# A change to a kernel

A Trainium2 kernel in raw Bass. Each change is traced through the code before it is run; then its result is given, and at the end why.

## The inputs

The reference program's inputs, by name, type and shape:

~~~text
x: float32 [2048, 64]
adj: int32 [2048, 2048]
L0_gnn_W: float32 [64, 64]
L0_gnn_a: float32 [128, 1]
L1_gnn_W: float32 [64, 64]
L1_gnn_a: float32 [128, 1]
L2_gnn_W: float32 [2, 64, 64]
L2_gnn_lin_w: float32 [2, 128, 32]
L2_gnn_lin_b: float32 [2, 32]
L2_gnn_attn: float32 [2, 32, 1]
L2_gnn_mlp_w: float32 [192, 64]
L2_gnn_mlp_b: float32 [64]
L3_gnn_w_k: float32 [64, 8]
L3_gnn_w_q: float32 [64, 8]
~~~

## The kernel

This version passes the check below. Parts that the changes do not touch are left out, as marked.

~~~python
import math
from contextlib import ExitStack
import concourse.bass as bass
from concourse import mybir
P = 128
N = 2048
F = 64
NB = N // P
CH = 1024
NCH = N // CH
CB = CH // P
HB = CB // 2
BANK = 512
U = 4
GAT = 4
EMB = 8
# ... lines 17 to 21 left out
SPAN = WIN * EXPS * 128 * (1 - 2.0 ** -12)
SLOPE = 0.2
PARTS = 3
KR = PARTS * PARTS * EMB
# ... lines 26 to 32 stand in the diff
    _at += _width
WIDTH = _at
def program(nc, xT_d, cst_d, adjT_d, out_d):
    f32, bf16, f8 = mybir.dt.float32, mybir.dt.bfloat16, mybir.dt.float8e4
# ... lines 37 to 39 left out
    with ctx:
        def sb(name, shape, dt=f32):
            return ctx.enter_context(nc.sbuf_tensor(name, shape, dt))
        def ps(name, shape):
            return ctx.enter_context(nc.psum_tensor(name, shape, f32))
        def sem(name):
            return ctx.enter_context(nc.semaphore(name))
# ... lines 47 to 53 left out
        wB = sb("wB", [P, N])
        aB = sb("aB", [P, N])
        KQ = wB[:].bitcast(bf16).rearrange("p (c t n) -> p c t n", c=NCH, t=2)
        accf = aB
        rowsum = aB[:].rearrange("p (c n) -> p c n", c=NCH)
        row3 = sb("row3", [PARTS, CH], bf16)
# ... lines 60 to 63 left out
        ident, center, pick = const("ident"), const("center"), const("pick")
        wt = const("wt").rearrange("p (l f) -> p l f", l=GAT)
        mw = const("mw").rearrange("p (t f) -> p t f", t=3)
        wkq, mb, win = const("wkq"), const("mb"), const("win")
        wTt = const("wTt")[0:F].rearrange("p (l k) -> p l k", l=GAT)
        av = const("av")[0:F].rearrange("p (l t) -> p l t", l=GAT)
# ... lines 70 to 73 left out
        ones3 = sb("ones3", [PARTS, P], bf16)
        onesf = sb("onesf", [P, F])
        onef2 = sb("onef2", [2, P])
        c16 = sb("c16", [P, P])
        mhalf = sb("mhalf", [P, CB])
        lnS = sb("lnS", [P, 1])
        cb = sb("cb", [P, 2])
        x = sb("x", [P, NCH, BANK])
        xq = sb("xq", [P, NCH, BANK])
        hq = sb("hq", [P, NCH, BANK])
        g = sb("g", [P, NCH, BANK])
        h0 = sb("h0", [P, NCH, BANK])
# ... lines 86 to 92 stand in the diff
        sq = sb("sq", [P, NCH, BANK])
        Wh = [sb(f"Wh{k}", [P, NB, F]) for k in range(2)]
        level = sb("level", [P, NB, WIN], bf16)
# ... lines 96 to 110 left out
        wS = sb("wS", [P, CB])
        r1 = sb("r1", [P, CB])
        r2 = sb("r2", [P, CB])
        w3 = sb("w3", [P, NB, PARTS], bf16)
        kq = sb("kq", [P, CB, 2, EMB])
        kqr = sb("kqr", [P, CB, 2, EMB])
        parts = sb("parts", [P, CB, 2, PARTS, EMB], bf16)
        Kst = sb("Kst", [P, CB, KPAD], bf16)
        Qst = sb("Qst", [P, CB, KPAD], bf16)
        vm = sb("vm", [P, CB])
        m3 = sb("m3", [P, CB, PARTS], bf16)
        seed = sb("seed", [P, 2])
        cg = h0
# ... lines 124 to 126 left out
        X = [ps(f"X{k}", [P, CH]) for k in range(2)]
        PROD = [ps(f"PROD{k}", [P, BANK]) for k in range(2)]
        S = ps("S", [P, BANK])
        M = ps("M", [P, BANK])
        EA = [M, S]
        EB = PROD
# ... lines 133 to 148 left out
        h_ready = sem("h_ready")
        var_psum = sem("var_psum")
        var_ready = sem("var_ready")
        r_ready = sem("r_ready")
# ... lines 153 to 157 left out
        wB_psum = sem("wB_psum")
        wB_ready = sem("wB_ready")
# ... lines 160 to 162 left out
        vext_ready = sem("vext_ready")
        vrow_psum = sem("vrow_psum")
# ... lines 165 to 171 left out
        nv_ready = sem("nv_ready")
        x_written = sem("x_written")
        x_masked = sem("x_masked")
# ... lines 175 to 181 stand in the diff
        c2_psum = sem("c2_psum")
        cg_ready = sem("cg_ready")
        sq2_ready = sem("sq2_ready")
# ... lines 185 to 205 left out
        block = ctx.enter_context(nc.Block())
        N_C = 7
        def blocks(c, hh):
            return slice(CB * c + HB * hh, CB * c + HB * (hh + 1))
        def bank(c, hh):
            return (EA, EB)[hh][c]
        def feat(hh):
            return slice(F * hh, F * (hh + 1))
        def cols(c):
            return slice(c * CH, (c + 1) * CH)
        def half_cols(c, hh):
            return slice(c * CH + hh * BANK, c * CH + (hh + 1) * BANK)
# ... lines 218 to 230 left out
        def _(pool):
            pool.memset(onesf[:], 1.0).then_inc(consts, 1)
            pool.memset(mhalf[:], -0.5).then_inc(consts, 1)
            pool.memset(ones3[:], 1.0).then_inc(consts, 1)
# ... lines 235 to 240 left out
            def inverse_root(dst, src):
                n_root[0] += 1
                pool.wait_ge(var_ready, n_root[0])
                pool.tensor_tensor(dst, src, mhalf[:], ALU.pow).then_inc(r_ready, 1)
            def below_one(c):
                pool.tensor_scalar(xq[:, c, :], x[:, c, :], -1.0, None, ALU.add).then_inc(xq_ready, 1)
            def mix_terms(c):
                pool.wait_ge(h0_ready, c + 1)
                pool.tensor_scalar(hq[:, c, :], h0[:, c, :], SLOPE, None, ALU.mult).then_inc(hq_ready, 1)
                pool.tensor_scalar(xq[:, c, :], h0[:, c, :], SLOPE, -(1 - SLOPE), ALU.mult, ALU.add).then_inc(xq_ready, 1)
            def part_of(t, c):
                return t[:, CB * c:CB * (c + 1)]
# ... lines 253 to 260 left out
                        pool.wait_ge(x_new, c + 1)
                        below_one(c)
            for c in range(NCH):
# ... lines 264 to 270 stand in the diff
            act.dma_start(cst[:], cst_d).then_inc(ld_c, 16)
            act.wait_ge(consts, N_C)
            def square(n):
                act.wait_ge(d_psum, n + 1)
                act.activation(sq[:, n % 2, :], EA[n % 2][:], ACT.Square).then_inc(sq_ready, 1)
            def w_row(n):
                act.wait_ge(wrow_psum, n + 1)
                act.activation(row3[:], EB[n % 2][:].bitcast(bf16)[0:PARTS, :], ACT.Copy).then_inc(wrow_ready, 1)
            def w_broadcast(n):
# ... lines 280 to 286 stand in the diff
                for c in range(NCH):
                    act.activation(aB[:, cols(c)], X[c][:], ACT.Identity, bias=nv[:, 1:2],
                                   scale=nv[:, 0:1]).then_inc(nv_ready, 1)
# ... lines 290 to 292 left out
                if t >= U:
                    act.wait_ge(p_free, (t - U) // 2 + 1)
                act.activation(prob[:, t % U, :], X[t % 2][:], ACT.Exp, bias=v2[l % 2][:, k:k + 1]).then_inc(p_ready, 1)
# ... lines 296 to 301 stand in the diff
                    ins = act.activation(eo[:], o[:], ACT.Exp)
                else:
                    ins = act.activation(eo[:], o[:], ACT.Exp, bias=lnS[:, 0:1])
                ins.then_inc(e_ready, 1)
            def centred_copy(c):
                act.wait_ge(c2_psum, c + 1)
                act.activation(cg[:, c, :], EB[c][:], ACT.Copy).then_inc(cg_ready, 1)
                act.activation(sq[:, c, :], EB[c][:], ACT.Square).then_inc(sq2_ready, 1)
            def kq_rows(c):
                act.wait_ge(kT_psum, c + 1)
                for t in range(2):
                    act.activation(KQ[0:KPAD, c, t, :], bank(c, t)[:].bitcast(bf16)[0:KPAD, :],
                                   ACT.Copy).then_inc(kT_ready, 1)
            for n in range(NCH):
                square(n)
            for n in range(NCH):
                w_row(n)
                w_broadcast(n)
            for b in range(NB):
                act.wait_ge(adj_ready, b + 1)
                act.activation(adj[:, b, :], nadj[:, b, :], ACT.Identity, bias=1.0,
# ... lines 323 to 354 stand in the diff
            kq_rows(1)
            def max_row(c):
                act.wait_ge(mrow_psum, c + 1)
                act.activation(KQ[KPAD:KPAD + PARTS, c, 0, :], (M, S)[c][:].bitcast(bf16)[0:PARTS, :],
                               ACT.Copy).then_inc(mrow_ready, 1)
# ... lines 360 to 363 left out
            def turned(n):
                act.wait_ge(zT_psum, n + 1)
                q, c = n // NCH, n % NCH
                new = Y[q % 2][:, CB * c:CB * (c + 1), :].rearrange("p (h b) f -> p b h f", h=2)
                act.activation(new, (S, M)[n % 2][:].rearrange("p (b h f) -> p b h f", b=HB, h=2),
                               ACT.Copy).then_inc(y_ready, 1)
# ... lines 370 to 380 left out
        def _(pe):
            pe.wait_ge(consts, N_C)
            pe.wait_ge(ld_c, 16)
            for l in range(2):
                for t in range(2):
                    pe.matmul(M[0:F, 2 * l + t:2 * l + t + 1], lwT[:, l, t * F:(t + 1) * F],
                              atv[:, l:l + 1], start=True, stop=True)
                last = pe.matmul(M[:, 8 + l:9 + l], lbv[:, l:l + 1].broadcast_to([32, P]), atv[:, l:l + 1],
# ... lines 389 to 391 left out
            for l in range(GAT):
                last = pe.matmul(M[:, 16 + 2 * l:18 + 2 * l], wTt[:, l, :], av[:, l, :], start=True, stop=True)
# ... lines 394 to 396 left out
            def centre(n):
                if n >= 2:
                    pe.wait_ge(x_new, n - 1)
                pe.matmul(EA[n % 2][:], center, x[:, n % 2, :], start=True, stop=True).then_inc(d_psum, 1)
            def column_sums(c, at):
                for b in range(CB):
                    hh, bb = b // HB, b % HB
                    last = pe.matmul(bank(c, hh)[:, at + bb:at + bb + 1], sq[feat(hh), c, bb * P:(bb + 1) * P],
                                     onesf[feat(hh), 0:1], start=True, stop=True)
# ... lines 406 to 410 left out
            def features(n):
                lf, c = n // 2, n % 2
                src = g if lf < 3 else h1
                if lf < 3:
                    pe.wait_ge(g_ready, n + 1)
                    pe.wait_ge(var_ready, n + 1)
                else:
                    pe.wait_ge(h_ready, c + 1)
                for b in range(CB):
                    hh, bb = b // HB, b % HB
                    last = pe.matmul(bank(c, hh)[:, bb * (F + 2):(bb + 1) * (F + 2)], src[feat(hh), c, bb * P:(bb + 1) * P],
                                     wt[feat(hh), lf, :], start=True, stop=True)
                last.then_inc(wh_psum, 1)
            def w_rows(n):
                c = n % 2
                pe.wait_ge(w3_ready, n + 1)
                for b in range(CB):
                    last = pe.transpose(EB[c][:].bitcast(bf16)[0:PARTS, b * P:(b + 1) * P], w3[:, CB * c + b, :], identb[:])
                last.then_inc(wrow_psum, 1)
            def w_broadcast(n):
# ... lines 431 to 437 stand in the diff
                for b in range(CB):
                    hh, bb = b // HB, b % HB
                    col = rr[:, CB * c + b:CB * c + b + 1].broadcast_to([P, F])
                    last = pe.matmul(EB[c][feat(hh), bb * P:(bb + 1) * P], col, ident, start=True, stop=True)
                last.then_inc(rb_psum, 1)
            def value_range(l):
                pe.wait_ge(vext_ready, l + 1)
                pe.transpose(M[0:2, 0:P], vext[:], ident).then_inc(vrow_psum, 1)
                pe.wait_ge(diag_ready, l + 1)
                pe.matmul(M[:, 0:2], onef2[:], diag2[:], start=True, stop=True).then_inc(range_psum, 1)
            def top_levels(l):
                pe.wait_ge(level_ready, l + 1)
                for jb in range(NB):
                    if l == 0:
                        pe.wait_ge(adj8_ready, jb + 1)
                    for q in range(4):
                        last = pe.matmul(M[WIN * q:WIN * (q + 1), :], level[:, jb, :],
                                         adj[:, jb, q * BANK:(q + 1) * BANK], start=jb == 0, stop=jb == NB - 1)
                last.then_inc(top_psum, 1)
                pe.wait_ge(code_ready, l + 1)
                for q in range(4):
                    rows = slice(WIN * q, WIN * (q + 1))
                    last = pe.matmul(X[q // 2][:, (q % 2) * BANK:(q % 2 + 1) * BANK], c16[rows, :], code[rows, :],
                                     start=True, stop=True)
                last.then_inc(nv_psum, 1)
            def mask(l, c, k):
                t = NB * (NCH * l + c) + k
                pe.wait_ge(x_written, t + 1)
                for hh in range(2):
                    last = pe.matmul(X[t % 2][:, hh * BANK:(hh + 1) * BANK], bigI[:], nadj[:, k, half_cols(c, hh)],
                                     start=False, stop=True, skip_group_check=True)
                last.then_inc(x_masked, 1)
            def products(l, c, k):
                t = NB * (NCH * l + c) + k
                pe.wait_ge(p_ready, t + 1)
                for hh in range(2):
                    pe.matmul(PROD[c][feat(hh), :], Wh[l % 2][:, k, :], prob[:, t % U, hh * BANK:(hh + 1) * BANK],
                              start=k == 0, stop=k == NB - 1)
            def sums(l, c, k):
                t = NB * (NCH * l + c) + k
                if k == 1 and t > 1:
                    pe.wait_ge(s_copied, NCH * l + c)
                for strip in range(4):
                    tile, hh = t - 1 + strip // 2, strip % 2
                    last = pe.matmul(S[32 * strip:32 * strip + 32, :], onesf[:, 0:32],
                                     prob[:, tile % U, hh * BANK:(hh + 1) * BANK], start=k == 1, stop=k == NB - 1)
# ... lines 484 to 496 stand in the diff
            def centre_mlp(c):
                pe.wait_ge(x_new, 2 * 2 + c + 1)
                pe.matmul(EA[c][:], center, x[:, c, :], start=True, stop=True).then_inc(d_psum, 1)
            def centre_again(c):
                pe.wait_ge(g_ready, 6 + c + 1)
                pe.wait_ge(var_ready, 6 + c + 1)
                pe.matmul(EB[c][:], center, g[:, c, :], start=True, stop=True).then_inc(c2_psum, 1)
            def keys(c):
                pe.wait_ge(cg_ready, c + 1)
                pe.wait_ge(sq2_ready, c + 1)
                column_sums(c, 0)
                for b in range(CB):
                    hh, bb = b // HB, b % HB
                    last = pe.matmul(bank(c, hh)[:, 16 + bb * 2 * EMB:16 + (bb + 1) * 2 * EMB],
                                     cg[feat(hh), c, bb * P:(bb + 1) * P], wkq[feat(hh), :], start=True, stop=True)
                last.then_inc(kq_psum, 1)
            def first_turn(c):
                for bb in range(HB):
                    last = pe.transpose(X[c][:, bb * P:(bb + 1) * P], cg[:, c, bb * P:(bb + 1) * P], ident)
                last.then_inc(y0_psum, 1)
            def key_rows(c):
                pe.wait_ge(kst_ready, c + 1)
                for t, st in enumerate((Kst, Qst)):
                    for b in range(CB):
                        last = pe.transpose(bank(c, t)[:].bitcast(bf16)[0:KPAD, b * P:(b + 1) * P], st[:, b, :], identb[:])
# ... lines 522 to 528 left out
            for n in range(NCH):
                features(n)
            for n in range(NCH):
# ... lines 532 to 595 stand in the diff
            pe.wait_ge(sq_ready, 8)
            pe.wait_ge(g_ready, 8)
            column_sums(1, 300).then_inc(var_psum, 1)
            centre_again(1)
            keys(1)
# ... lines 601 to 603 left out
            def score(s, c, jb, depth):
                for hh in range(2):
                    pe.matmul(X[s % 2][:, hh * BANK:(hh + 1) * BANK], bigI[:], nadj[:, jb, half_cols(c, hh)],
                              start=True, stop=False)
                for hh in range(2):
                    last = pe.matmul(X[s % 2][:, hh * BANK:(hh + 1) * BANK],
                                     KQ[0:depth, jb // CB, 1, (jb % CB) * P:(jb % CB + 1) * P],
                                     KQ[0:depth, c, 0, hh * BANK:(hh + 1) * BANK], start=False, stop=True)
                last.then_inc(s_ready, 1)
            def max_columns(c):
                pe.wait_ge(max_done, NB * (c + 1))
                for b in range(CB):
                    last = pe.transpose(PROD[b // HB][:, (b % HB) * P:(b % HB + 1) * P],
                                        accf[:, c * CH + b * P:c * CH + (b + 1) * P], ident)
                last.then_inc(maxT_psum, 1)
            def max_rows(c):
                pe.wait_ge(m3_ready, c + 1)
                for b in range(CB):
                    last = pe.transpose((M, S)[c][:].bitcast(bf16)[0:PARTS, b * P:(b + 1) * P], m3[:, b, :], identb[:])
# ... lines 623 to 636 left out
            def propagate(out, c, src, jb):
                for hh in range(2):
                    last = pe.matmul(out[feat(hh), :], src[:, jb, :], att[c][:, jb, hh * BANK:(hh + 1) * BANK],
# ... lines 640 to 689 left out
        def _(dve):
            steps = [0]
            def link(ins):
                steps[0] += 1
                ins.then_inc(dve_step, 1)
                dve.wait_ge(dve_step, steps[0])
            def signal(ins, s, value):
                ins.then_inc(s, 1)
                dve.wait_ge(s, value)
# ... lines 699 to 709 left out
            def variance(c, count):
# ... lines 711 to 716 left out
                ins.then_inc(var_ready, 1)
            def features(n):
                lf, c = n // 2, n % 2
                dst = uv[lf % 2]
                dve.wait_ge(wh_psum, n + 1)
                if lf < 3:
                    dve.wait_ge(r_ready, n + 1)
                for hh in range(2):
                    raw = bank(c, hh)[:, 0:HB * (F + 2)].rearrange("p (b f) -> p b f", f=F + 2)
                    b = blocks(c, hh)
                    if lf < 3:
                        ins = dve.tensor_tensor(dst[:, b, :], raw[:, :, F:F + 2], bcast(rr[:, b], 2), ALU.mult)
                    else:
                        ins = dve.tensor_copy(dst[:, b, :], raw[:, :, F:F + 2])
                    link(ins)
            def feature_rows(n):
                lf, c = n // 2, n % 2
                for hh in range(2):
                    raw = bank(c, hh)[:, 0:HB * (F + 2)].rearrange("p (b f) -> p b f", f=F + 2)
                    b = blocks(c, hh)
                    if lf < 3:
                        ins = dve.tensor_tensor(Wh[lf % 2][:, b, :], raw[:, :, 0:F], bcast(rr[:, b], F), ALU.mult)
                    else:
                        ins = dve.tensor_copy(Wh[lf % 2][:, b, :], raw[:, :, 0:F])
                    ins.then_inc(wh_ready, 1)
                u = uv[lf % 2][:, CB * c:CB * (c + 1), 0]
                if lf < 2:
                    link(dve.tensor_scalar(wS[:], u, -(1 - SLOPE), None, ALU.mult))
                else:
                    link(dve.tensor_scalar(wS[:], u, cb[:, lf - 2:lf - 1], -(1 - SLOPE), ALU.add, ALU.mult))
                signal(split(wS[:], [w3[:, CB * c:CB * (c + 1), k] for k in range(PARTS)]), w3_ready, n + 1)
            def value_levels(l):
# ... lines 749 to 752 left out
                dve.tensor_scalar(v8[par][:], v, 1 - SLOPE, None, ALU.mult)
                dve.tensor_scalar(v2[par][:], v, SLOPE, None, ALU.mult)
                dve.wait_ge(vrow_psum, l + 1)
                link(dve.tensor_reduce(rowx[:], M[0:2, 0:P], AX.X, ALU.max))
                dve.tensor_scalar(diag2[:], ident[0:2, 0:2], rowx[:], None, ALU.mult).then_inc(diag_ready, 1)
                dve.wait_ge(range_psum, l + 1)
                link(dve.tensor_copy(rng[:, 0:2], M[:, 0:2]))
                link(dve.tensor_scalar(rng[:, 2:3], rng[:, 0:1], rng[:, 1:2], 1e-30, ALU.add, ALU.max))
                link(dve.tensor_scalar(rng[:, 2:3], rng[:, 2:3], 1.0 / SPAN, None, ALU.mult))
                link(dve.reciprocal(rng[:, 3:4], rng[:, 2:3]))
                link(dve.tensor_scalar(vz[:], v, rng[:, 1:2], rng[:, 3:4], ALU.add, ALU.mult))
                link(dve.tensor_tensor(gridz[:], vz[:].unsqueeze(2).broadcast_to([P, NB, WIN]),
                                       win.unsqueeze(1).broadcast_to([P, NB, WIN]), ALU.add))
                dve.tensor_scalar(level[:].bitcast(i16), gridz[:], 0.0, float(TOP), ALU.max,
                                  ALU.min).then_inc(level_ready, 1)
                dve.tensor_scalar(nv[:, 0:1], rng[:, 2:3], -1.0, None, ALU.mult)
                dve.tensor_scalar(nv[:, 1:2], rng[:, 2:3], float(LOW * WIN), rng[:, 1:2], ALU.mult,
                                  ALU.add).then_inc(nv_param, 1)
            def top_codes(l):
                dve.wait_ge(top_psum, l + 1)
                dve.tensor_scalar(code, M[:].bitcast(i32), float(LOW * 2 ** 16), float(TOP * 2 ** 16), ALU.max,
                                  ALU.min).then_inc(code_ready, 1)
            def target_rows(l, c):
                dve.wait_ge(nv_ready, NCH * l + c + 1)
                dve.wait_ge(wB_ready, 2 * (2 * l + c + 1))
                a, w = aB[:, cols(c)], wB[:, cols(c)]
                link(dve.scalar_tensor_tensor(tbuf, a, SLOPE, w, ALU.mult, ALU.subtract))
                link(dve.tensor_tensor(a, a, tbuf, ALU.min))
            def exponents(l, c, k):
                t = NB * (NCH * l + c) + k
                if k >= 2 or c:
                    dve.wait_ge(p_ready, t - 1)
                elif k == 1:
# ... lines 786 to 796 stand in the diff
                base = x[:, c, :] if l < 2 else hq[:, c, :]
                dst = (x, x, h1, h2)[l][:, c, :]
                dve.wait_ge(xq_ready, min(n, 4 + c) + 1)
                if l >= 2:
                    dve.wait_ge(hq_ready, c + 1)
                link(dve.scalar_tensor_tensor(t1[:], o[:], s, base, ALU.mult, ALU.add))
                dve.wait_ge(e_ready, n + 1)
                link(dve.scalar_tensor_tensor(eo[:], eo[:], s, xq[:, c, :], ALU.min, ALU.add))
                ins = dve.tensor_tensor(dst, t1[:], eo[:], ALU.max)
                if l < 2:
                    signal(ins, x_new, n + 1)
                else:
                    signal(ins, h_ready, n - 3)
            def input_rows(c):
                dve.wait_ge(rb_psum, c + 1)
                signal(dve.tensor_tensor(h0[:, c, :], g[:, c, :], EB[c][:], ALU.mult), h0_ready, c + 1)
            def mlp_rows(c):
                dve.wait_ge(mlp_psum, c + 1)
                for hh in range(2):
                    ins = dve.scalar_tensor_tensor(x[feat(hh), c, :], bank(c, hh)[feat(hh), :], mb[feat(hh), :],
                                                   x[feat(hh), c, :], ALU.add, ALU.add)
                    if hh == 0:
                        link(ins)
# ... lines 820 to 826 stand in the diff
                b = slice(CB * c, CB * (c + 1))
# ... lines 828 to 834 stand in the diff
                for hh in range(2):
                    raw = bank(c, hh)[:, 16:16 + HB * 2 * EMB].rearrange("p (b e) -> p b e", e=2 * EMB)
                    bb = blocks(c, hh)
                    half = slice(HB * hh, HB * (hh + 1))
                    dve.tensor_tensor(kq[:, half, 0, :], raw[:, :, 0:EMB], bcast(ffk[:, bb], EMB), ALU.mult)
                    link(dve.tensor_tensor(kq[:, half, 1, :], raw[:, :, EMB:], bcast(ff[:, bb], EMB), ALU.mult))
                link(dve.tensor_copy(parts[:, :, :, 0, :], kq[:]))
                link(dve.tensor_tensor(kqr[:], kq[:], parts[:, :, :, 0, :], ALU.subtract))
                link(dve.tensor_copy(parts[:, :, :, 1, :], kqr[:]))
                link(dve.tensor_tensor(kqr[:], kqr[:], parts[:, :, :, 1, :], ALU.subtract))
                link(dve.tensor_copy(parts[:, :, :, 2, :], kqr[:]))
                if c:
                    dve.wait_ge(kT_psum, c)
                Ks = Kst[:, :, 0:KR].rearrange("p n (a r) -> p n a r", a=PARTS)
                Qs = Qst[:, :, 0:KR].rearrange("p n (a b e) -> p n a b e", a=PARTS, b=PARTS)
                for t in range(PARTS):
                    dve.tensor_copy(Ks[:, :, t, :], parts[:, :, 0, :, :].rearrange("p n a e -> p n (a e)"))
                    ins = dve.tensor_copy(Qs[:, :, :, t, :], parts[:, :, 1, :, :])
                signal(ins, kst_ready, c + 1)
            def first_rows(c):
                dve.wait_ge(y0_psum, c + 1)
                b = slice(CB * c, CB * (c + 1))
                new = Y[1][:, b, :].rearrange("p (h b) f -> p b h f", h=2)
                old = X[c][:, 0:BANK].rearrange("p (b h f) -> p b h f", b=HB, h=2)
                scale = ff[:, b].rearrange("p (h b) -> p b h", h=2).unsqueeze(3).broadcast_to([P, HB, 2, F])
                dve.tensor_tensor(new, old, scale, ALU.mult).then_inc(y0_ready, 1)
            dve.wait_ge(consts, N_C)
            dve.wait_ge(ld_c, 16)
            dve.tensor_copy(identb[:], ident).then_inc(dve_const, 1)
            dve.tensor_scalar(bigI[:], ident, BIG, None, ALU.mult).then_inc(dve_const, 1)
            dve.wait_ge(pe_prep, 1)
            dve.tensor_copy(cb[:], M[:, 8:10])
            dve.tensor_copy(av[:, 2:4, :], M[0:F, 0:4].rearrange("p (l t) -> p l t", l=2)).then_inc(prep_ready, 1)
            dve.wait_ge(pe_prep, 2)
            dve.tensor_copy(wt[:, :, F:F + 2],
                            M[:, 16:16 + 2 * GAT].rearrange("p (l t) -> p l t", l=GAT)).then_inc(prep_ready, 1)
# ... lines 871 to 880 left out
            for n in range(NCH):
                features(n)
                feature_rows(n)
            for l in range(GAT):
                value_levels(l)
# ... lines 886 to 921 stand in the diff
                    clip(2 * l + 3, 2 * l + 4, 2 * l + 4)
# ... lines 923 to 936 stand in the diff
            def column_max(c):
                dve.wait_ge(maxT_psum, c + 1)
                for b in range(2):
                    ins = dve.tensor_reduce(vm[:, HB * b:HB * (b + 1)], PROD[b][:].rearrange("p (b n) -> p b n", b=HB),
                                            AX.X, ALU.max)
                link(ins)
                link(dve.tensor_scalar(vm[:], vm[:], -1.0, None, ALU.mult))
                if c:
                    dve.wait_ge(mrow_psum, c)
                signal(split(vm[:], [m3[:, :, k] for k in range(PARTS)]), m3_ready, c + 1)
            for s in range(NCH * NB):
                c = s // NB
                dve.wait_ge(s_ready, s + 1)
                signal(dve.tensor_tensor(accf[:, cols(c)], accf[:, cols(c)], X[s % 2][:], ALU.max), max_done, s + 1)
# ... lines 951 to 957 stand in the diff
                q, c = n // NCH, n % NCH
                dve.wait_ge(q_psum, n + 1)
                if n > 1:
                    dve.wait_ge(zT_psum, n - 1)
                src = PROD[c][:] if q % 2 == 0 else X[1][:, c * BANK:(c + 1) * BANK]
                ins = dve.tensor_tensor(z[n % 2], src, recB[c], ALU.mult)
                signal(ins, z_ready, n + 1)
                if q != 2:
                    coef = (1.0, 0.5, 0, 1.0 / 6.0)[q]
                    ins = dve.scalar_tensor_tensor(x[:, c, :], z[n % 2], coef, x[:, c, :], ALU.mult, ALU.add)
                    if q == 3:
                        ins.then_inc(out_ready, 1)
                    else:
                        link(ins)
            dve.wait_ge(maxT_psum, NCH)
            for c in range(NCH):
                link(dve.memset(rowsum[:, c, :], 0.0))
                for k in range(NB):
                    dve.wait_ge(a_ready, NB * c + k + 1)
                    ins = dve.tensor_tensor(rowsum[:, c, :], rowsum[:, c, :], att[c][:, k, :], ALU.add)
                    if k < NB - 1:
                        link(ins)
# ... lines 980 to 989 stand in the diff
    import numpy as np
    import concourse.bacc as bacc
    from concourse.bass_utils import run_bass_kernel_spmd
    a = {k: np.asarray(v) for k, v in inputs.items()}
    w = np.stack([a["L0_gnn_W"], a["L1_gnn_W"], a["L2_gnn_W"][0], a["L2_gnn_W"][1]])
    cst = np.zeros((P, WIDTH), dtype=np.float32)
    def put(name, value, rows=slice(None)):
        at, width = CONST[name]
# ... lines 998 to 1006 stand in the diff
        wide = np.zeros((F, GAT, F + 2), dtype=np.float32)
        wide[:, :, 0:F] = w.transpose(1, 0, 2)
        put("wt", wide.reshape(F, -1), rows)
        put("mw", a["L2_gnn_mlp_w"].reshape(3, F, F).transpose(1, 0, 2).reshape(F, -1), rows)
        put("wkq", np.concatenate([a["L3_gnn_w_k"], a["L3_gnn_w_q"]], axis=1), rows)
        put("mb", a["L2_gnn_mlp_b"].reshape(F, 1), rows)
    put("win", LOW - np.arange(WIN) * (EXPS * 128))
    wT = w.transpose(2, 0, 1)
    put("wTt", np.concatenate([wT, wT], axis=2).reshape(F, -1), slice(0, F))
    av = np.zeros((F, GAT, 2), dtype=np.float32)
    for l, name in enumerate(("L0_gnn_a", "L1_gnn_a")):
        av[:, l, :] = a[name].reshape(2, F).T
    put("av", av.reshape(F, -1), slice(0, F))
# ... lines 1020 to 1022 left out
    arrays = {
        "xT": a["x"].reshape(NCH, 2, BANK, F).transpose(0, 1, 3, 2).reshape(NCH, P, BANK),
# ... lines 1025 to 1027 left out
    arrays = {"in_" + k: np.ascontiguousarray(v) for k, v in arrays.items()}
# ... lines 1029 to 1031 left out
    out = nc.dram_tensor("out", (NCH, P, BANK), mybir.dt.float32, kind="ExternalOutput").ap()
# ... lines 1033 to 1035 left out
    return outT.reshape(NCH, 2, F, BANK).transpose(0, 1, 3, 2).reshape(N, F)
~~~

## The check

Each version is built for the chip and then run in the instruction-level simulator with its race detector on. The run must end, and the outputs must be finite and agree with the reference within bounds. A version can fail by a data race, a semaphore race, a deadlock, NaN or inf, wrong values, a read of memory that it has not written, or a refusal by the build. The simulator fills memory that was never written with NaN and refuses most reads of bytes that still belong to an earlier tile. The race detector takes semaphore waits and drains, with what follows from them, as order. Queue order serves between TensorE's matmuls and transposes, except in the row-tile case below; on another engine it does not order a compute instruction's write after an earlier compute instruction's read, whatever the distance. It also counts as data races, when nothing orders them, two engines on one PSUM bank and 32-partition quadrant, reads included; two matmuls from different row tiles of one tiling mode into one bank and quadrant; and two Pool instructions in which different Q7 cores both read or both write the same 16 partitions, the cores being counted from each operand's start partition. A wait on an engine's compute instruction covers its earlier compute instructions. Most reads of SBUF or PSUM bytes last written under another tensor's name are refused, padding included.

## Change 1, to the kernel above

~~~diff
--- before.py
+++ after.py
@@ -26,7 +26,7 @@
 KPAD = 96
 CONST = {}
 _at = 0
-for _name, _width in (("ident", P), ("center", P), ("pick", P), ("wt", GAT * (F + 2)), ("mw", 3 * F), ("wkq", 2 * EMB),
+for _name, _width in (("ident", P), ("center", P), ("pick", 2), ("wt", GAT * (F + 2)), ("mw", 3 * F), ("wkq", 2 * EMB),
                       ("mb", 1), ("win", WIN), ("wTt", GAT * P), ("av", GAT * 2), ("lwT", 2 * P), ("atv", 2),
                       ("lbv", 2)):
     CONST[_name] = (_at, _width)
@@ -86,7 +86,8 @@
         h1 = sb("h1", [P, NCH, BANK])
         h2 = g
         sS = sb("sS", [P, BANK])
-        rec = sb("rec", [P, BANK])
+        pS = sb("pS", [P, BANK])
+        rec8 = sb("rec8", [P, CB])
         o = sb("o", [P, BANK])
         eo = sb("eo", [P, BANK])
         t1 = sS
@@ -175,7 +176,10 @@
         p_ready = sem("p_ready")
         p_free = sem("p_free")
         s_copied = sem("s_copied")
+        p_copied = sem("p_copied")
         sum_psum = sem("sum_psum")
+        rec_ready = sem("rec_ready")
+        rec_psum = sem("rec_psum")
         o_ready = sem("o_ready")
         e_ready = sem("e_ready")
         mlp_psum = sem("mlp_psum")
@@ -264,7 +268,6 @@
                 mix_terms(c)
             for c in range(NCH):
                 inverse_root(part_of(rr, c), part_of(var, c))
-            for c in range(NCH):
                 inverse_root(part_of(ff, c), part_of(var, c))
         @block.scalar
         def _(act):
@@ -280,7 +283,7 @@
                 c = n % 2
                 act.wait_ge(wB_psum, n + 1)
                 for hh in range(2):
-                    act.activation(wB[:, half_cols(c, hh)], bank(c, hh)[:], ACT.Copy).then_inc(wB_ready, 1)
+                    act.activation(wB[:, half_cols(c, hh)], (M, EB[c])[hh][:], ACT.Copy).then_inc(wB_ready, 1)
             def shift_rows(l):
                 act.wait_ge(nv_psum, l + 1)
                 act.wait_ge(nv_param, l + 1)
@@ -296,6 +299,7 @@
             def sum_copy(l, c):
                 act.wait_ge(p_free, (NCH * l + c + 1) * NB // 2)
                 act.activation(sS[:], S[:], ACT.Copy).then_inc(s_copied, 1)
+                act.activation(pS[:], PROD[c][:], ACT.Copy).then_inc(p_copied, 1)
             def elu_exp(l, c):
                 act.wait_ge(o_ready, NCH * l + c + 1)
                 if l < 2:
@@ -323,32 +327,33 @@
                                saturate=False).then_inc(adj8_ready, 1)
             for l in range(GAT):
                 shift_rows(l)
+                if l:
+                    w_row(2 * l + 1)
                 for k in range(NB):
                     exponential(l, 0, k)
+                    if k == 3 and l:
+                        w_broadcast(2 * l + 1)
                 for k in range(NB):
                     exponential(l, 1, k)
-                    if k == 2:
+                    if k == 1:
                         sum_copy(l, 0)
                     if k == 5:
                         elu_exp(l, 0)
-                    if k == 8 and l < 2:
+                    if k == 9 and l < 2:
                         square(2 * l + 2)
-                    if k == 10 and l == 3:
+                    if k == 11 and l == 3:
                         square(2 * GAT - 2)
                     if k == 14:
                         if l < 3:
                             w_row(2 * l + 2)
                         else:
                             centred_copy(0)
-                    if k == 15 and l < 3:
-                        w_broadcast(2 * l + 2)
                 sum_copy(l, 1)
+                if l < 3:
+                    w_broadcast(2 * l + 2)
                 elu_exp(l, 1)
                 if l < 2:
                     square(2 * l + 3)
-                if l < 3:
-                    w_row(2 * l + 3)
-                    w_broadcast(2 * l + 3)
             square(2 * GAT - 1)
             centred_copy(1)
             kq_rows(0)
@@ -431,7 +436,7 @@
                 c = n % 2
                 pe.wait_ge(wrow_ready, n + 1)
                 for hh in range(2):
-                    last = pe.matmul(bank(c, hh)[:], ones3[:], row3[:, hh * BANK:(hh + 1) * BANK], start=True, stop=True)
+                    last = pe.matmul((M, EB[c])[hh][:], ones3[:], row3[:, hh * BANK:(hh + 1) * BANK], start=True, stop=True)
                 last.then_inc(wB_psum, 1)
             def root_broadcast(c):
                 pe.wait_ge(wB_ready, 2 * (4 + c + 1))
@@ -484,13 +489,22 @@
                 last.then_inc(p_free, 1)
             def total(l, c):
                 pe.wait_ge(s_copied, NCH * l + c + 1)
-                pe.matmul(EA[c][:], pick, sS[:], start=True, stop=True).then_inc(sum_psum, 1)
+                for bb in range(HB):
+                    last = pe.matmul(EA[c][:, 2 * bb:2 * bb + 2], sS[:, bb * P:(bb + 1) * P], pick, start=True, stop=True)
+                last.then_inc(sum_psum, 1)
+            def reciprocal_rows(l, c):
+                pe.wait_ge(rec_ready, NCH * l + c + 1)
+                for bb in range(HB):
+                    for hh in range(2):
+                        col = rec8[:, 2 * bb + hh:2 * bb + hh + 1].broadcast_to([P, F])
+                        last = pe.matmul(EA[c][feat(hh), bb * P:(bb + 1) * P], col, ident, start=True, stop=True)
+                last.then_inc(rec_psum, 1)
             def mlp(c):
                 pe.wait_ge(o_ready, NCH * 3 + c + 1)
-                for hh in range(2):
-                    for k, src in enumerate((h0, h1, h2)):
-                        if k == 2 and hh == 0:
-                            pe.wait_ge(h_ready, NCH + c + 1)
+                for k, src in enumerate((h0, h1, h2)):
+                    if k == 2:
+                        pe.wait_ge(h_ready, NCH + c + 1)
+                    for hh in range(2):
                         last = pe.matmul(bank(c, hh)[feat(hh), :], mw[feat(hh), k, :], src[feat(hh), c, :],
                                          start=k == 0, stop=k == 2)
                 last.then_inc(mlp_psum, 1)
@@ -532,64 +546,73 @@
                 w_rows(n)
                 w_broadcast(n)
             for l in range(GAT):
-                value_range(l)
+                if l == 0:
+                    value_range(0)
                 top_levels(l)
+                if l:
+                    w_rows(2 * l + 1)
                 if l == 2:
-                    for c in range(NCH):
-                        root_broadcast(c)
+                    root_broadcast(0)
                 pe.wait_ge(nv_ready, NCH * (l + 1))
                 mask(l, 0, 0)
                 mask(l, 0, 1)
                 for c in range(NCH):
-                    for k in range(NB):
-                        if k == 0 and l == 2:
+                    for p in range(NB // 2):
+                        k = 2 * p
+                        if p == 0 and l == 2:
                             pe.wait_ge(h0_ready, c + 1)
                         products(l, c, k)
-                        if k % 2:
-                            sums(l, c, k)
-                        if k + 2 < NB:
+                        products(l, c, k + 1)
+                        if p < NB // 2 - 1:
                             mask(l, c, k + 2)
+                            mask(l, c, k + 3)
                         elif c == 0:
-                            mask(l, 1, k + 2 - NB)
+                            mask(l, 1, 0)
+                            mask(l, 1, 1)
+                        sums(l, c, k + 1)
                         if c == 0:
+                            if p == 0 and l:
+                                w_broadcast(2 * l + 1)
+                            if p == 2 and l == 2:
+                                root_broadcast(1)
                             continue
-                        if k == 2:
+                        if p == 0:
                             total(l, 0)
+                        if p == 1:
+                            reciprocal_rows(l, 0)
                         if l < 2:
-                            if k == 6:
+                            if p == 3:
                                 centre(2 * l + 2)
-                            if k == 9:
+                            if p == 4:
                                 variances(2 * l + 2, 300)
-                            if k == 10:
+                        if l < 3:
+                            if p == 5:
                                 features(2 * l + 2)
-                        if l == 2 and k == 7:
-                            features(2 * l + 2)
-                        if l < 3:
-                            if k == 12:
+                            if p == 6:
                                 w_rows(2 * l + 2)
-                            if k == 14:
+                            if p == 7:
                                 w_broadcast(2 * l + 2)
                         else:
-                            if k == 6:
+                            if p == 3:
                                 mlp(0)
-                            if k == 8:
+                            if p == 4:
                                 centre_mlp(0)
-                            if k == 10:
+                            if p == 5:
                                 pe.wait_ge(sq_ready, 7)
                                 pe.wait_ge(g_ready, 7)
                                 column_sums(0, 300).then_inc(var_psum, 1)
-                            if k == 12:
+                            if p == 6:
                                 centre_again(0)
-                            if k == 15:
+                            if p == 7:
                                 keys(0)
                 total(l, 1)
+                reciprocal_rows(l, 1)
                 if l < 2:
                     centre(2 * l + 3)
                     variances(2 * l + 3, 300)
                 if l < 3:
                     features(2 * l + 3)
-                    w_rows(2 * l + 3)
-                    w_broadcast(2 * l + 3)
+                    value_range(l + 1)
             first_turn(0)
             mlp(1)
             centre_mlp(1)
@@ -786,11 +809,15 @@
                     dve.wait_ge(nv_ready, NCH * (l + 1))
                 dve.scalar_tensor_tensor(X[t % 2][:], wB[:, cols(c)], v8[l % 2][:, k:k + 1], aB[:, cols(c)], ALU.max,
                                          ALU.add).then_inc(x_written, 1)
+            def reciprocals(l, c):
+                n = NCH * l + c
+                dve.wait_ge(sum_psum, n + 1)
+                dve.reciprocal(rec8[:], EA[c][:, 0:CB]).then_inc(rec_ready, 1)
             def normalised(l, c):
                 n = NCH * l + c
-                dve.wait_ge(sum_psum, n + 1)
-                link(dve.reciprocal(rec[:], EA[c][:]))
-                signal(dve.tensor_tensor(o[:], PROD[c][:], rec[:], ALU.mult), o_ready, n + 1)
+                dve.wait_ge(rec_psum, n + 1)
+                dve.wait_ge(p_copied, n + 1)
+                signal(dve.tensor_tensor(o[:], pS[:], EA[c][:], ALU.mult), o_ready, n + 1)
             def activated(l, c):
                 n = NCH * l + c
                 s = 1.0 if l < 2 else 1 - SLOPE
@@ -820,7 +847,7 @@
                 signal(ins, x_new, 2 * 2 + c + 1)
             def norms(c):
                 dve.wait_ge(kq_psum, c + 1)
-                dve.wait_ge(r_ready, 6 + NCH)
+                dve.wait_ge(r_ready, 7 + 2 * c)
                 for hh in range(2):
                     b = blocks(c, hh)
                     link(dve.tensor_tensor(var[:, b], bank(c, hh)[:, 0:HB], rr[:, b], ALU.mult))
@@ -828,7 +855,7 @@
                 link(dve.tensor_tensor(var[:, b], var[:, b], rr[:, b], ALU.mult))
                 dve.tensor_scalar(var[:, b], var[:, b], 1e-24, None, ALU.max).then_inc(var_ready, 1)
             def keys(c):
-                dve.wait_ge(r_ready, 6 + NCH + c + 1)
+                dve.wait_ge(r_ready, 8 + 2 * c)
                 b = slice(CB * c, CB * (c + 1))
                 link(dve.tensor_tensor(ff[:, b], ff[:, b], rr[:, b], ALU.mult))
                 link(dve.tensor_scalar(ffk[:, b], ff[:, b], 1.0 / math.sqrt(EMB), None, ALU.mult))
@@ -886,36 +913,42 @@
                 if l == 0:
                     for b in range(2, NB):
                         convert(b)
+                else:
+                    feature_rows(2 * l + 1)
                 top_codes(l)
                 if l == 2:
-                    for c in range(NCH):
-                        input_rows(c)
+                    input_rows(0)
                 target_rows(l, 0)
                 for k in range(NB):
                     exponents(l, 0, k)
                     if k == 8:
                         target_rows(l, 1)
+                    if k == 10 and l == 2:
+                        input_rows(1)
                 for k in range(NB):
                     exponents(l, 1, k)
-                    if k == 5:
+                    if k == 4:
+                        reciprocals(l, 0)
+                    if k == 6:
                         normalised(l, 0)
                     if k == 7:
                         activated(l, 0)
                     if l < 2:
                         if k == 10:
                             clip(2 * l + 2, 2 * l + 3, 2 * l + 3)
-                        if k == 11:
+                        if k == 12:
                             variance(0, 2 * l + 3)
-                    if k == 13 and l < 3:
+                    if k == 14 and l < 3:
                         features(2 * l + 2)
                         feature_rows(2 * l + 2)
                     if l == 3:
-                        if k == 9:
+                        if k == 10:
                             mlp_rows(0)
-                        if k == 11:
+                        if k == 12:
                             clip(0, 7, 7)
-                        if k == 13:
+                        if k == 14:
                             variance(0, 7)
+                reciprocals(l, 1)
                 normalised(l, 1)
                 activated(l, 1)
                 if l < 2:
@@ -923,14 +956,15 @@
                     variance(1, 2 * l + 4)
                 if l < 3:
                     features(2 * l + 3)
-                    feature_rows(2 * l + 3)
+            norms(0)
             mlp_rows(1)
             clip(1, 8, 8)
             variance(1, 8)
-            for c in range(NCH):
-                norms(c)
-                keys(c)
-                first_rows(c)
+            keys(0)
+            norms(1)
+            first_rows(0)
+            keys(1)
+            first_rows(1)
             dve.memset(accf[:], -BIG).then_inc(accf_clear, 1)
             dve.memset(KQ[KPAD:KPAD + PARTS, :, 1, :], 1.0).then_inc(accf_clear, 1)
             dve.wait_ge(accf_clear, 2)
@@ -951,7 +985,7 @@
                 if s == NB + 5:
                     column_max(0)
             column_max(1)
-            def reciprocals(c):
+            def row_reciprocals(c):
                 dve.wait_ge(rowsum_psum, c + 1)
                 link(dve.reciprocal(recB[c], (M, X[0])[c][:, 0:BANK]))
             def scaled(n):
@@ -980,10 +1014,10 @@
                     else:
                         signal(ins, rowsum_ready, c + 1)
                     if c and k == 4:
-                        reciprocals(0)
+                        row_reciprocals(0)
                     if c and k == 5:
                         scaled(0)
-            reciprocals(1)
+            row_reciprocals(1)
             for n in range(1, 4 * NCH):
                 scaled(n)
 def kernel(**inputs):
@@ -998,9 +1032,9 @@
         cst[rows, at:at + width] = value
     put("ident", np.eye(P))
     put("center", np.kron(np.eye(2), np.eye(F) - 1.0 / F))
-    pick = np.zeros((P, P))
+    pick = np.zeros((P, 2))
     for strip in range(4):
-        pick[32 * strip, F * (strip % 2):F * (strip % 2 + 1)] = 1.0
+        pick[32 * strip, strip % 2] = 1.0
     put("pick", pick)
     for hh in range(2):
         rows = slice(F * hh, F * (hh + 1))
~~~

### Trace

1. Hunks in order.
- `pick` narrows from P to 2 columns.
- `rec` is replaced by `pS` and `rec8` [P, 8].
- Semaphores `p_copied`, `rec_ready`, `rec_psum` are added.
- Pool roots run rr0, ff0, rr1, ff1.
- Act and PE `w_broadcast` use `(M, EB[c])` instead of `bank(c, hh)`.
- `sum_copy` also copies PROD[c] to pS.
- The Act schedule moves: odd-n `w_row` and `w_broadcast` go into the next layer.
- `total` writes 8 columns; `reciprocal_rows` is new; the `mlp` loops swap.
- The PE loop goes in pairs, and `value_range(l + 1)` ends a layer.
- DVE gains `reciprocals`; `normalised` reads pS and EA[c].
- `norms` and `keys` wait on 7+2c and 8+2c, and the DVE tail is reordered.
- The host fills `pick` as [P, 2].

2. Operands of `total`. The stationary operand is `sS[:, bb*P:(bb+1)*P]` (128 by 128), the moving one `pick` (128 by 2), the output columns 2bb..2bb+1. Rows 32*strip hold half strip%2, and `pick[32 * strip, strip % 2] = 1.0`, so column 2bb+hh holds the sum of node hh*512+bb*128+p. The reciprocal covers columns 0:8, all written for bb = 0..3. `reciprocal_rows` multiplies a broadcast column by ident, giving rec8[n] on 64 rows at columns bb*P. Orientation and coverage agree. `o = pS * EA[c]` has one PSUM tensor input, as the Trainium skill's PSUM page demands.

3. Does pS or rec8 get overwritten too early? `reciprocals(l,1)` follows `normalised(l,0)`, which waited for `rec_psum`. Act writes pS for (l,1) after p_free 16(l+1), which needs masks after x_written of k = 15, later on DVE than `normalised(l,0)` at k = 6. Closed by those waits. PROD[0] is rewritten by `features(2l+2)` only after var_ready or h_ready, behind DVE's `p_copied` wait.

4. Does the paired loop deadlock? At c = 0, p = 0: products 0 and 1, masks 2 and 3 (x_written 4, for which DVE needs p_ready 2), sums(1), `w_broadcast(2l+1)`. Act did `w_row` before exp 0 and waits for wB_psum after exp 3, whose mask is already issued. At c = 1, p = 0: masks 18 and 19 need exps up to 17; sums(1) waits for s_copied 2l+1, given after Act's k = 1. Act needs p_free 8(2l+1), from the sums(15) of c = 0, already issued. At p = 6 mask 15 needs DVE k = 15, behind `features` at k = 14, which needs wh_psum from p = 5. `w_rows` follows, then Act's `w_row` after exp 14, exp 15, and products(15) at p = 7. No cycle.

5. Bank of the w broadcast, in the layers. For l >= 1, odd n goes to M and PROD[1] while S holds sums and PROD[0] products; M was last read by `top_codes`, covered by code_ready. `total(l,0)` rewrites M after s_copied 2l+1, an Act instruction after its M read at k = 3. Even n reads M on Act after `sum_copy(l,1)`; `value_range(l+1)` waits for vext_ready l+2, which DVE raises after `activated(l,1)` waited for e_ready, an Act increment after that read. Closed.

6. Bank of the w broadcast, in the prologue. n = 0: PE writes M and PROD[0], and Act reads both. n = 1: PE waits for wrow_ready 2, which Act raises in `w_row(1)` after its n = 0 reads, so rewriting M is ordered. Act then waits for wB_psum 2 and reads `(M, EB[1])[0]`, that is M, into wB. Who orders the next PE write of M after this read? The PE stream continues at once with `if l == 0: value_range(0)`, whose lines are `pe.wait_ge(vext_ready, l + 1)` and `pe.transpose(M[0:2, 0:P], vext[:], ident)`. There is no wait on wB_ready.

7. Could vext_ready 1 carry that order? DVE reaches `value_levels(0)` straight after `feature_rows(1)`, whose last act is to raise w3_ready 2. PE's `w_rows(1)`, Act's `w_row(1)`, PE's broadcast and Act's M read all come after that. The start of `value_levels` is left out, four lines forming v and vext; the printed DVE waits on wB_ready come only in `target_rows`. On the printed lines PE may write M quadrant 0 while Act reads all of M. Before the change, `bank(1, 0)` was S for n = 1, so Act's last M read was of n = 0, covered by wrow_ready 2. The PE queue orders its own matmuls only, and the Trainium skill's PSUM page asks for a semaphore guard by bank and quadrant. This is a write against an unordered read.

8. root_broadcast and input_rows. `root_broadcast(1)` waits for wB_ready 12, raised by Act after layer 2's k = 3, before p = 2 needs it. DVE reads PROD[1] at k = 10, and products(2,1,0) waits for h0_ready 2. Closed.

9. Root counts in the tail. DVE increments var_ready by: variance(0) makes 7, `norms(0)` 8, variance(1) 9, `norms(1)` 10. Pool's rr0, ff0, rr1, ff1 wait for 7, 8, 9, 10, which fits, and `norms` 7+2c and `keys` 8+2c fit r_ready.

10. Do the unchanged var_ready waits still fit? `centre_again(c)` keeps `pe.wait_ge(var_ready, 6 + c + 1)`. For c = 0 this is 7, right. For c = 1 it is 8, formerly variance(1), since both `norms` followed it. Now `norms(0)` raises 8 before `mlp_rows(1)`, `clip(1, 8, 8)` and `variance(1, 8)`.

11. What does that leave open? PE issues `column_sums(1, 300).then_inc(var_psum, 1)`, then `centre_again(1)`, which writes all of `EB[1]` = PROD[1]. `column_sums` put the hh = 1 half into `bank(1, 1)`, also PROD[1], and variance(1) reads it on DVE. Its body is partly left out, but it raises the ninth var_ready. g_ready 8 is already awaited before the column sums. So nothing holds the centring matmul behind DVE's read of PROD[1]: a second data race, with overwritten sums possible.

12. Weighing. Steps 2 to 5 and 8 close. Step 7's M conflict is met first, in the prologue; step 11's stale count comes near the end and is independent of it. Both are missing orders between engines on one PSUM bank and quadrant, and the detector judges them by order, not timing. Wrong values could follow, but the race should be reported sooner. The forecast is a data race, first on M between Act's `w_broadcast(1)` copy and PE's `value_range(0)` transpose.

Verdict before the run: it fails with a data race (chance of passing: 4 in 100).

### Result

The version failed with a data race.

~~~text
PsumBankConflict: PSUM bank conflict (core 0): Activation READ(M) and the earlier PE WRITE(M) both use PSUM bank 7, partitions 0-31, and nothing orders them: the earlier instruction is PE instruction #65 and engine Activation is only synchronized with PE instructions through #64.
Prior Instruction I-833 :  PE Matmult wait:S[vext_ready]>=1 out=[dt.float32@M_set:[[512, 2], [1, 128]]] in=[dt.float32@cst_set:[[1543, 128], [1, 128]], dt.float32@vext_set:[[2, 128], [1, 2]]] start_tensor_calc=True stop_tensor_calc=True is_transpose=True tile_size=(128, 32) tile_position=(0, 0)  update:S[vrow_psum]++1
Current Instruction I-144 : ACT Activation wait:S[wB_psum]>=2 out=[dt.float32@wB_set+1024:[[2048, 128], [1, 512]]] in=[dt.float32@M_set:[[512, 128], [1, 512]], 0, 1, 0] func=ActivationFunctionType.Copy  update:S[wB_ready]++1
~~~

## Trying a fix

Steps 6 and 7 found it: PE I-833, waiting only for vext_ready 1, transposes into M, bank 7, while Act I-144, after wB_psum 2, reads M. A wB_ready wait is missing. Steps 10 and 11 found the stale var_ready count of centre_again(1), also mended here.

~~~diff
--- before.py
+++ after.py
@@ -514,5 +514,5 @@
             def centre_again(c):
                 pe.wait_ge(g_ready, 6 + c + 1)
-                pe.wait_ge(var_ready, 6 + c + 1)
+                pe.wait_ge(var_ready, 7 + 2 * c)
                 pe.matmul(EB[c][:], center, g[:, c, :], start=True, stop=True).then_inc(c2_psum, 1)
             def keys(c):
@@ -548,4 +548,5 @@
             for l in range(GAT):
                 if l == 0:
+                    pe.wait_ge(wB_ready, 2 * NCH)
                     value_range(0)
                 top_levels(l)
~~~

The prologue raises wB_ready to 4 through Act copies that need only broadcasts PE has already issued, so the new wait orders the M read and cannot deadlock. centre_again now waits for 7 and 9, the counts of variance(0) and variance(1); norms(1) raises 10 only after keys(1). Later layers already order M through e_ready and vext_ready. The remaining risk is a fault in the moved tail or in left-out lines. Chance of passing: 84 in 100.

The patched version passed the check.

The run confirms that with both edits no check fails; it was not run on a chip. The `wB_ready` wait gives a real order and cures the M fault. Its count of 4 also covers the copy of PROD[1], where 3 would cover M. Sending the n = 1 broadcast to S, as before the change, would also remove this conflict on M. The `7 + 2 * c` hunk was not tested alone.

## Why change 1 failed

The checker's bank-and-quadrant rule decides, which the Trainium skill's PSUM page also states. Before the change the n = 1 broadcast used S, and `wrow_ready` 2 covered Act's last prologue read of M. For the second fault, a wait on a shared counter orders only what raised that count or came before it.

A chip could be harmed: by the PSUM page, a PE write meeting a ScalarE read there raises `PSUM_COLLISION` and mostly gives the reader wrong data. Whether the two overlap in time was not run.

The trace in hindsight. The forecast before the first run was right: the message names the pair of step 6, and steps 6 and 7 decide and hold. Step 7 rested partly on the left-out start of `value_levels`, which the message settles. Steps 10 and 11 name a second fault, with the body of `variance` partly left out: `centre_again(1)` waits for 8 where variance(1) gives 9. No run showed that race. The patched version waits for `7 + 2 * c`, which is 9, so it does not have it. Step 3 is incomplete, though its conclusion stands: `features(2l+2)` is not always the first to rewrite PROD[0]. In layers 0 and 1 the column sums come earlier, behind the `x_new` wait of `centre(2l+2)`, and in layer 3 it is `mlp(0)`, behind `o_ready` 7; DVE raises both after its `p_copied` wait.

To carry over. When a change moves a broadcast to another PSUM bank for the steady loop, also check the prologue calls of the same helper: name the next PE write of the new bank and the semaphore that puts it after Act's last read. When increments of a shared counter are reordered, recompute every wait on it, unchanged ones included.
